# A change to a kernel

A Trainium2 kernel in raw Bass. Each change is traced through the code before it is run; then its result is given, and at the end why.

## The inputs

From the reference program:

~~~python
kernel_name = 'mk_adj_resnorm_d2_adj_r2_edbdba'
_drawn_inputs = setup_inputs
def setup_inputs(seed: int=0):
    np.random.seed(seed)
    _w = jnp.asarray
    def _rec_inputs():
        import jax
        import jax.numpy as jnp
        _gk = jax.random.key(seed)
        x = -0.0005207 + 1.001 * jax.random.normal(jax.random.fold_in(_gk, 1), (8192, 128), jnp.float32)
        _a = jax.random.bernoulli(jax.random.fold_in(_gk, 2), 0.000488281, (8192, 8192))
        _a = jnp.logical_or(_a, jnp.swapaxes(_a, -1, -2))
        _a = jnp.logical_or(_a, jnp.eye(8192, dtype=bool))
        adj = _a.astype(jnp.int32)
        return (x, adj)
    x, adj = _rec_inputs()
    def _L0_gnn_setup():
        import jax, jax.numpy as jnp
        import numpy as np
        ALPHA = 0.2
        MASK_VAL = -9000000000000000.0
        key = jax.random.key(seed)
        k1, k2, k3, k4 = jax.random.split(key, 4)
        N, Fin, Fout = (4096, 128, 128)
        h = jax.random.normal(k1, (N, Fin), dtype=jnp.float32)
        adj = jax.random.randint(k2, (N, N), 0, 2, dtype=jnp.int32)
        W = jax.random.normal(k3, (Fin, Fout), dtype=jnp.float32) * 0.06
        a = jax.random.normal(k4, (2 * Fout, 1), dtype=jnp.float32) * 0.06
        return {'h': h, 'adj': adj, 'W': W, 'a': a}
    _L0_gnn_all = _L0_gnn_setup()
    _L0_gnn_in = {k: v for k, v in _L0_gnn_all.items() if k in ('W', 'a')}
    del _L0_gnn_all
    def _L1_gnn_setup():
        import jax, jax.numpy as jnp
        import numpy as np
        N = 8192
        F_IN = 128
        F_OUT = 128
        key = jax.random.key(seed)
        k1, k2, k3 = jax.random.split(key, 3)
        x = jax.random.normal(k1, (N, F_IN), dtype=jnp.float32)
        adj = jax.random.randint(k2, (N, N), 0, 2, dtype=jnp.int32)
        stdv = np.sqrt(6.0 / (2 * F_IN + F_OUT)).astype(np.float32)
        weight = jax.random.uniform(k3, (2 * F_IN, F_OUT), dtype=jnp.float32, minval=-stdv, maxval=stdv)
        bias = jnp.zeros((F_OUT,), dtype=jnp.float32)
        return {'x': x, 'adj': adj, 'weight': weight, 'bias': bias}
    _L1_gnn_all = _L1_gnn_setup()
    _L1_gnn_in = {k: v for k, v in _L1_gnn_all.items() if k in ('weight', 'bias')}
    del _L1_gnn_all
    return {'x': x, 'adj': adj, 'L0_gnn_W': _L0_gnn_in['W'], 'L0_gnn_a': _L0_gnn_in['a'], 'L1_gnn_weight': _L1_gnn_in['weight'], 'L1_gnn_bias': _L1_gnn_in['bias']}
def setup_inputs(seed=0):
    import zlib
    import numpy as np
    out = dict(_drawn_inputs(seed))
    spreads = {'L1_gnn_bias': (0.0, 0.1)}
    factors = {}
    for name, (base, spread) in spreads.items():
        noise = np.random.default_rng([zlib.crc32(name.encode()), seed]).standard_normal(out[name].shape)
        drawn = base * np.exp(spread * noise) if base else spread * noise
        out[name] = jnp.asarray(drawn.astype(out[name].dtype))
    for name, factor in factors.items():
        out[name] = (out[name] * factor).astype(out[name].dtype)
    return out
~~~

## The kernel

This version passes the check below. Parts that the changes do not touch are left out, as marked.

~~~python
from contextlib import ExitStack
import concourse.bass as bass
from concourse import mybir
ALU = mybir.AluOpType
ACT = mybir.ActivationFunctionType
AX = mybir.AxisListType
F32 = mybir.dt.float32
BF16 = mybir.dt.bfloat16
F16 = mybir.dt.float16
F8 = mybir.dt.float8e4
U16 = mybir.dt.uint16
I32 = mybir.dt.int32
P = 128
# ... lines 14 to 18 left out
UNIT = 16
HALF = 8
MASK_SLOTS = 8
EDGE_SLOTS = 4
# ... lines 23 to 32 left out
ALPHA = 0.2
def adj_resnorm_kernel(nc, x, adj, w0, a0, w1, b1, consts, out):
    N, F = x.shape
    NG = N // GROUP
    NJ = N // P
    UPG = NJ // UNIT
    FD = F + 1
# ... lines 40 to 46 stand in the diff
    wh_dram = nc.dram_tensor("wh_rows", [N, F], F32, kind="Internal").ap()
    x1_dram = nc.dram_tensor("x1_rows", [N, F], F32, kind="Internal").ap()
    parts_dram = nc.dram_tensor("x1_parts", [N, ROW], F16, kind="Internal").ap()
    ctx = ExitStack()
    with ctx:
        def sb(name, shape, dt):
            return ctx.enter_context(nc.sbuf_tensor(name, shape, dt))
        def sem(name):
            return ctx.enter_context(nc.semaphore(name))
        words = sb("words", [P, NG, NJ * WPG], U16)
        factors = sb("factors", [P, 2, NJ, ROW], F16)
        adj_ring = sb("adj_ring", [P, ADJ_SLOTS, TPG, COLS], I32)
        edge_ring = sb("edge_ring", [P, EDGE_SLOTS, UNIT, P], U16)
# ... lines 60 to 63 left out
        cols = sb("cols", [P, 12, NJ], F32)
        one = sb("one", [P, 24], F32)
        mean_row = sb("mean_row", [P, FD], F32)
# ... lines 67 to 75 left out
        wh_top = sb("wh_top", [P, NX], F32)
        x_sums = sb("x_sums", [P, NX], F32)
# ... lines 78 to 81 left out
        s_col, t_col, t_big, e_col, f_col, u_col, v_col, y_col, uy_col, vy_col, e_den, f_den = \
            (cols[:, k, :] for k in range(12))
        t_max, _, wh_max, wh_one, neg_t, neg_ft, inv_wh, scale_e, ones, sum_x = (one[:, k:k + 1] for k in range(10))
        t_max, t_spread = top_low[:, 2:3], wide_one[:, 7:8]
        half_max, row_max, neg_max, half_sum, row_sum = (wide_one[:, a:b] for a, b in ((0, 2), (2, 3), (3, 4), (4, 6), (6, 7)))
        minus_half, inv_den, flag, var_eps, rstd, minus_mean, shift = (one[:, k:k + 2] for k in range(10, 24, 2))
        nd = row_sums[:, :, 0:FD]
        hidden = row_sums[:, :, 0:F]
        scaled = row_sums[:, :, FD:FD + F]
        exp_in = part_sums[:, :, 0:F]
        wh = words[:, NG // 2:, :].rearrange("p g w -> p (g w)").bitcast(F32)[:, 0:NJ * F]\
            .rearrange("p (j f) -> p j f", f=F)
        early = words[:, 2:NG // 2, :].rearrange("p g w -> p (g w)").bitcast(F32)
        sizes, at, early_of = dict(product=3 * UNIT * F, wq=F + 2, w_turn=P, a_sb=2,
                                   s_turn=P, sum_xb=P), 0, {}
# ... lines 97 to 106 stand in the diff
        ring_1_bytes = ring_1.bitcast(F8)
        turned = level_ring[:, 0, :, :].rearrange("p j r -> p (j r)").bitcast(F32)[:, 0:2 * TPG * P]
        acc = [ctx.enter_context(nc.psum_tensor(f"acc{k}", [P, 512], F32)) for k in range(2 * TPG)]
# ... lines 110 to 116 stand in the diff
        parts_in = [sem(f"parts_in{k}") for k in range(NJ // HALF)]
# ... lines 118 to 131 stand in the diff
        pos_copied, neg_added, nd_ok, flag_ok, full_ok, inv_den_ok, hidden_ok, exp_in_ok, exp_ok, elu_ok = (
            sem(n) for n in "pos_copied neg_added nd_ok flag_ok full_ok inv_den_ok hidden_ok exp_in_ok exp_ok elu_ok".split())
        y_ok, stats_ok, mv_ok, var_ok, rstd_ok, minus_ok, shift_ok, x1_ok, high_part, low_part = (
            sem(n) for n in "y_ok stats_ok mv_ok var_ok rstd_ok minus_ok shift_ok x1_ok high_part low_part".split())
        fill_ok, relu_ok, scaled_ok = sem("fill_ok"), sem("relu_ok"), sem("scaled_ok")
        (low_ok, spread_ok, wide_ok, wh_saved, wh_out, w_t_in, w_wh_in, w_adj_in, w_x_in, w_stored, w_parts_in, w_step,
         w_max, w_exp, w_turned, w_copied, w_sum, w_hidden, w_elu_in, w_elu, w_y, w_stats, w_mv, w_var, w_rstd, w_x1, w_high,
         w_low, w_masks) = (sem(n) for n in (
            "low_ok spread_ok wide_ok wh_saved wh_out w_t_in w_wh_in w_adj_in w_x_in w_stored w_parts_in w_step "
            "w_max w_exp w_turned w_copied w_sum w_hidden w_elu_in w_elu w_y w_stats w_mv w_var w_rstd w_x1 w_high "
            "w_low w_masks").split())
        mask1_ok, mask1_used, acc1_done, copied1, nd1_ok, inv1_ok, mean1_ok, turned1, turned1_ok, proj1_ok, xb1_ok = (
            sem(n) for n in ("mask1_ok mask1_used acc1_done copied1 nd1_ok inv1_ok mean1_ok turned1 turned1_ok "
                             "proj1_ok xb1_ok").split())
        y1_ok, stats1_ok, mv1_ok, var1_ok, rstd1_ok, out_ok = (
            sem(n) for n in "y1_ok stats1_ok mv1_ok var1_ok rstd1_ok out_ok".split())
        x_tiles = x.rearrange("(j p) f -> p j f", p=P)
# ... lines 149 to 154 left out
        s_rows = s_dram[0:NJ, :].rearrange("(g j) p -> g (j p)", g=NG)
        t_row_dram = s_dram[NJ:2 * NJ, :].rearrange("j p -> (j p)")
# ... lines 157 to 167 left out
        edge_bytes = edge_ring[:, :, :, :].bitcast(F8).rearrange("p s j (r b) -> p s j b r", b=TPG)
# ... lines 169 to 176 left out
        def _(sp):
            def load_adj(g, c):
                sp.wait_ge(packed, UPG * g + c + 1)
                sp.dma_start(adj_ring[:, c % ADJ_SLOTS, :, :], adj_tiles[g, :, :, c * COLS:(c + 1) * COLS])\
                    .then_inc(adj_in[c % ADJ_SLOTS], 16)
            def load_s(g, slot):
                sp.dma_start(s_row[:, slot, :], s_rows[g, :].partition_broadcast(P)).then_inc(s_row_in[slot], 16)
# ... lines 184 to 191 left out
                sp.dma_start(rows_x[:, :, :], x_rows[g]).then_inc(rows_in, 16)
            sp.sem_inc(packed, ADJ_SLOTS)
# ... lines 194 to 207 stand in the diff
            sp.dma_start(bias_row[:, :], b1.partition_broadcast(P)).then_inc(bias_in, 16)
            sp.wait_ge(s_turn_ok, 1)
# ... lines 210 to 216 left out
            with sp.If(wide > 0):
                sp.dma_start(wh_dram.rearrange("(j p) f -> p j f", p=P), wh).then_inc(wh_out, 16)
                sp.wait_ge(wh_out, 16)
            sp.sem_inc(wh_saved, 1)
            def group(g, slot, first=False, adj_next=True, s_next=True):
                if adj_next:
                    for c in range(UPG):
# ... lines 224 to 231 left out
            with sp.Fori(0, NG // 2 - 2) as n:
# ... lines 233 to 253 left out
            with sp.If(wide > 0):
                for k in range(NJ // HALF):
                    sp.wait_ge(parts_in[k], 16)
                sp.wait_ge(mask1_ok, UPG)
# ... lines 258 to 262 left out
                with sp.Fori(0, NJ) as i:
# ... lines 264 to 268 left out
                sp.wait_ge(w_stored, 32 * (NJ + 1))
                sp.dma_start(factors[:, 0, :, :], parts_tiles).then_inc(w_parts_in, 16)
# ... lines 271 to 276 left out
            with sp.Fori(1, NG) as g:
# ... lines 278 to 284 left out
        def _(pool):
            pool.memset(minus_half, -0.5).then_inc(half_ok, 1)
            pool.wait_ge(t_top_ok, 1)
            pool.wait_ge(low_ok, 2)
# ... lines 289 to 314 stand in the diff
                pool.tensor_scalar(var_eps, mv[:, :, 1], EPS, None, ALU.add).then_inc(var_sem, TPG)
                pool.wait_ge(var_sem, n)
                pool.tensor_tensor(rstd, var_eps, minus_half, ALU.pow).then_inc(rstd_sem, TPG)
            def softmax_rows(g):
                pool.wait_ge(half_ok, 1)
                pool.wait_ge(neg_added, TPG * (g + 1))
                pool.tensor_tensor(nd, nd, row_sums[:, :, FD:ROW], ALU.add).then_inc(nd_ok, 1)
                for b in range(TPG):
                    pool.wait_ge(mean_ok, 1)
                    pool.wait_ge(flag_ok, g + 1)
                    pool.tensor_scalar(part_sums[:, b, 0:FD], mean_row[:, :], flag[:, b:b + 1], None, ALU.mult)\
                        .then_inc(fill_ok, 1)
                pool.wait_ge(fill_ok, TPG * (g + 1))
                pool.tensor_tensor(nd, nd, part_sums[:, :, 0:FD], ALU.add).then_inc(full_ok, 1)
                for b in range(TPG):
                    pool.wait_ge(half_ok, 1)
                    pool.wait_ge(inv_den_ok, g + 1)
                    pool.tensor_scalar(hidden[:, b, :], hidden[:, b, :], inv_den[:, b:b + 1], wh_one,
                                       ALU.mult, ALU.mult).then_inc(hidden_ok, 1)
# ... lines 334 to 338 left out
                pool.tensor_scalar(hidden, hidden, 0.0, -1.0, ALU.max, ALU.add).then_inc(relu_ok, 1)
            def elu_and_residual(g, first=False):
                pool.wait_ge(relu_ok, g + 1)
                pool.wait_ge(exp_ok, g + 1)
                pool.tensor_tensor(hidden, hidden, exp_in, ALU.add).then_inc(elu_ok, 1)
# ... lines 344 to 347 left out
                pool.tensor_tensor(rows_y[:, :, :], hidden, rows_x[:, :, :], ALU.add).then_inc(y_ok, 1)
            def scale_and_shift(g):
                inverse_deviation(TPG * (g + 1), mv_ok, var_ok, rstd_ok)
                pool.tensor_scalar(minus_mean, mv[:, :, 0], -1.0, None, ALU.mult).then_inc(minus_ok, TPG)
                pool.wait_ge(minus_ok, TPG * (g + 1))
                pool.wait_ge(rstd_ok, TPG * (g + 1))
                pool.tensor_tensor(shift, minus_mean, rstd, ALU.mult).then_inc(shift_ok, TPG)
            def low_parts(g):
                pool.wait_ge(half_ok, 1)
                pool.wait_ge(x1_ok, TPG * (g + 1))
                pool.tensor_scalar(scaled, rows_y[:, :, :], X_SCALE, None, ALU.mult).then_inc(scaled_ok, 1)
                pool.wait_ge(scaled_ok, g + 1)
                pool.wait_ge(high_part, g + 1)
                pool.tensor_tensor(parts[:, :, FD:FD + F], scaled, parts[:, :, 0:F], ALU.subtract).then_inc(low_part, 1)
# ... lines 362 to 368 left out
            with pool.Fori(1, NG - 1) as g:
                output_0(g)
            scale_and_shift(NG - 1)
            with pool.If(is_wide(pool) > 0):
                with pool.Fori(TPG, TPG * NJ + 1, TPG) as n:
                    inverse_deviation(n, w_mv, w_var, w_rstd)
            with pool.Fori(TPG, TPG * NG + 1, TPG) as n:
                inverse_deviation(n, mv1_ok, var1_ok, rstd1_ok)
        @block.scalar
        def _(act):
            act.wait_ge(consts_in, 16)
            act.activation(pack_w[:, :], consts_sb[:, P:P + WPT], ACT.Copy).then_inc(pack_w_ok, 1)
            act.wait_ge(w0_turned, 1)
# ... lines 382 to 401 stand in the diff
            copy_words(0, 1)
# ... lines 403 to 411 stand in the diff
                    act.wait_ge(mask_used, 8 * g + h + 1)
                    act.sem_inc(slot_free, 1)
# ... lines 414 to 418 left out
            def copy_positive(g, first=False):
                if not first:
                    act.wait_ge(elu_ok, g)
                for b in range(TPG):
                    act.wait_ge(acc_done, 3 * g + 2 * b + 1)
                    act.activation(part_sums[:, b, :], acc[2 * b][:, 0:ROW], ACT.Copy,
                                   scale=u_col[:, bass.ds(TPG * g + b, 1)]).then_inc(pos_copied, 1)
            def exponential(g):
                act.wait_ge(exp_in_ok, g + 1)
                act.activation(exp_in, exp_in, ACT.Exp).then_inc(exp_ok, 1)
            def high_parts(g, first=False):
# ... lines 430 to 434 left out
                act.activation(parts[:, :, 0:F], rows_y[:, :, :], ACT.Copy, scale=X_SCALE).then_inc(high_part, 1)
            def next_words(g, c, last=False):
                if not (last and c >= 2):
                    copy_words(g + c // 2, (c + 2) % UPG)
# ... lines 439 to 445 left out
            def group(g, slot, loads, second=False, last=False):
                act.wait_ge(s_row_in[slot], 16 * loads)
                for h in range(8):
                    scores(g, slot, h)
                    if second and h == UPG + 1:
                        act.wait_ge(wh_saved, 1)
                        act.wait_ge(e_low_ok, UPG)
                        act.wait_ge(f_low_ok, UPG)
                    if h % 2:
                        next_words(g, h // 2, last)
# ... lines 456 to 458 left out
                        exponential(g - 1)
                    if h == 6:
# ... lines 461 to 475 stand in the diff
                group(2 * n, 0, n + 1)
                group(2 * n + 1, 1, n + 1)
            group(NG - 2, 0, NG // 2)
            group(NG - 1, 1, NG // 2, last=True)
# ... lines 480 to 483 left out
            with act.If(is_wide(act) > 0):
                with act.Fori(0, NJ) as i:
                    act.wait_ge(w_max, i + 2)
                    for k in range(2):
                        act.activation(prob[k], prob[k], ACT.Exp, bias=neg_max, accum_out=half_sum[:, k:k + 1])\
                            .then_inc(w_exp, 1)
                    for q in range(NX):
                        act.wait_ge(w_turned, NX * i + q + 1)
                        act.wait_ge(w_sum, NX * i + q + 1)
                        act.activation(prob_t[q % 2], turn_ps[q % 2][:, :], ACT.Copy).then_inc(w_copied, 1)
                    act.wait_ge(w_elu_in, i + 1)
                    act.activation(mean_row[:, 0:F], mean_row[:, 0:F], ACT.Exp).then_inc(w_elu, 1)
                    act.wait_ge(w_x1, i + 1)
                    act.activation(parts[:, 0, 0:F], rows_y[:, 0, :], ACT.Copy, scale=X_SCALE).then_inc(w_high, 1)
            def copy_sums(g, first=False):
# ... lines 499 to 503 left out
                act.activation(part_sums[:, 0, :], acc[0][:, 0:ROW], ACT.Copy).then_inc(copied1, 1)
                act.wait_ge(mask1_used, UPG * (g + 1) + RING_1)
                act.activation(part_sums[:, 1, :], acc[1][:, 0:ROW], ACT.Copy).then_inc(copied1, 1)
            def copy_turned_1(g, first=False):
# ... lines 508 to 510 left out
                act.activation(turned, turn_ps[0][:, :], ACT.Copy).then_inc(turned1_ok, 1)
            copy_sums(0, True)
            copy_turned_1(0, True)
            with act.Fori(1, NG) as g:
# ... lines 515 to 517 left out
        def _(pe):
# ... lines 519 to 522 left out
            pe.transpose(turn_ps[0][:, 0:P], wq[:, 0:F], ident).then_inc(w0_turned, 1)
            pe.wait_ge(w_turn_ok, 1)
            pe.wait_ge(a0_in, 16)
# ... lines 526 to 554 stand in the diff
                    pe.wait_ge(words_ok, UPG * g + c - 1)
            def pack(c):
                for j in range(UNIT):
                    for t in range(TPG):
                        low_bytes = adj_ring[:, c % ADJ_SLOTS, t, j * P:(j + 1) * P].bitcast(F8)\
                            .rearrange("p (c b) -> p c b", b=4)[:, :, 0]
# ... lines 561 to 574 stand in the diff
            pack(1)
            pe.wait_ge(sum_xb_ok, 1)
            pe.matmul(turn_ps[1][:, 0:F], sum_xb, wq[:, 0:F], start=True, stop=True).then_inc(mean_made, 1)
            for c in range(2, UPG):
                packable(0, c)
                pack(c)
            def multiply(g, h, factors_in=False, first=False):
                pe.wait_ge(mask_ok, 8 * g + h + 1)
                pe.sem_inc(masks_there, 1)
                for a in range(2 * TPG):
                    b, neg = a // 2, a % 2
                    if factors_in and a < 2:
                        pe.wait_ge((e_low_ok, f_low_ok)[neg], h // 2 + 1)
# ... lines 588 to 590 left out
                    for j in range(HALF):
# ... lines 592 to 594 left out
                        m = pe.matmul(acc[a][:, 0:ROW], mask, factors[:, neg, jj, :],
                                      start=(jj == 0), stop=(jj == NJ - 1))
# ... lines 597 to 599 left out
            def group(g, first=False, last=False):
                for c in range(UPG):
# ... lines 602 to 607 left out
            pe.wait_ge(den_hi_ok, 4)
# ... lines 609 to 612 left out
            with pe.If(is_wide(pe) > 0):
# ... lines 614 to 616 left out
                def wide_turn(i, q):
                    pe.wait_ge(w_copied, NX * i + q + 1)
# ... lines 619 to 623 left out
                with pe.Fori(0, NJ) as i:
                    pe.wait_ge(w_exp, 2 * i + 2)
                    pe.wait_ge(w_hidden, i + 1)
                    for q in range(NX):
                        wide_turn(i, q)
                        pe.wait_ge(w_copied, NX * i + q + 3)
# ... lines 630 to 634 left out
                pe.wait_ge(w_masks, UPG)
            def multiply_1(g, c, first=False):
                pe.wait_ge(mask1_ok, UPG * g + c + 1)
# ... lines 638 to 662 left out
            def project(g, first=False):
# ... lines 664 to 666 left out
                for b in range(TPG):
                    for k in range(2):
                        m = pe.matmul(turn_ps[1][:, b * F:(b + 1) * F],
# ... lines 670 to 672 left out
            def group_1(g, first=False, second=False):
                for c in range(UPG):
# ... lines 675 to 682 left out
            with pe.Fori(2, NG) as g:
# ... lines 684 to 687 left out
        def _(dve):
            dve.memset(ones, 1.0).then_inc(ones_ok, 1)
# ... lines 690 to 711 stand in the diff
            dve.tensor_reduce(wh_one, wh_top[:, :], AX.X, ALU.max).then_inc(wh_one_ok, 1)
            dve.tensor_scalar(t_big, t_col, -BIG, None, ALU.mult).then_inc(t_big_ok, 1)
            dve.wait_ge(x_t_ok, NX)
            dve.tensor_reduce(sum_x, x_sums[:, :], AX.X, ALU.add).then_inc(sum_x_ok, 1)
            dve.wait_ge(sum_x_ok, 1)
            dve.tensor_scalar(sum_xb, ident, 0.0, sum_x, ALU.mult, ALU.add).then_inc(sum_xb_ok, 1)
# ... lines 718 to 730 stand in the diff
            dve.reciprocal(inv_wh, wh_one).then_inc(inv_ok, 1)
            dve.wait_ge(inv_ok, 1)
# ... lines 733 to 746 stand in the diff
                for k in bits:
                    to = dst[:, :, k * WPG:(k + 1) * WPG]
# ... lines 749 to 753 left out
            def masks(g, c, output=None, second=False):
                dve.wait_ge(mask_used, 8 * g + 2 * c + 2)
                dve.wait_ge(words_ok, UPG * g + c + 1)
                if output == "sums":
                    add_negative(g - 1, second)
                unpack(g, c, edge_ring, c % EDGE_SLOTS, range(0, 6))
                if output == "sums":
                    find_empty(g - 1)
                unpack(g, c, edge_ring, c % EDGE_SLOTS, range(6, 8)).then_inc(unpacked, 1)
# ... lines 763 to 765 left out
                elif output == "statistics":
# ... lines 767 to 772 left out
            def negative(g, c, k):
                dve.wait_ge(unpacked, UPG * g + c + 1)
                dve.wait_ge(score_ok, 8 * g + 2 * c + k + 1)
                level = level_ring[:, (2 * c + k) % MASK_SLOTS, :, :]
                dve.tensor_tensor(level, level, edge_ring[:, c % EDGE_SLOTS, k * HALF:(k + 1) * HALF, :],
                                  ALU.bitwise_and).then_inc(neg_ready, 1)
            def positive(g, c, k):
                dve.wait_ge(neg_ready, 8 * g + 2 * c + k + 1)
# ... lines 781 to 791 stand in the diff
                for b in range(TPG):
                    dve.wait_ge(pos_copied, TPG * g + b + 1)
# ... lines 794 to 797 left out
                    dve.scalar_tensor_tensor(out=row_sums[:, b, :], in0=acc[2 * b + 1][:, 0:ROW],
                                             scalar=v_col[:, bass.ds(TPG * g + b, 1)], in1=part_sums[:, b, :],
                                             op0=ALU.mult, op1=ALU.add).then_inc(neg_added, 1)
# ... lines 801 to 806 left out
            def statistics(g, stats_sem, rows_ok=None):
                dve.wait_ge(y_ok if rows_ok is None else rows_ok, g + 1)
# ... lines 809 to 816 left out
            def normalise(g, rstd_sem, done):
                dve.wait_ge(rstd_sem, TPG * (g + 1))
                for b in range(TPG):
                    dve.tensor_scalar(rows_y[:, b, :], rows_y[:, b, :], mv[:, b, 0:1], rstd[:, b:b + 1],
                                      ALU.subtract, ALU.mult).then_inc(done, 1)
            def group(g, second=False):
                masks(g, 0)
                masks(g, 1, "sums", second)
# ... lines 825 to 832 stand in the diff
            dve.wait_ge(exp_cols_ok, 4)
            dve.wait_ge(mean_ok, 1)
            dve.wait_ge(one_row_ok, 1)
            group(1, second=True)
            with dve.Fori(2, NG - 1) as g:
                group(g)
            group(NG - 1)
            def masks_1(g, c):
                dve.wait_ge(mask1_used, UPG * g + c + 1)
                unpack(g, c, ring_1, c).then_inc(mask1_ok, 1)
            def means_1(g, first=False):
# ... lines 844 to 846 left out
                dve.tensor_tensor(nd, part_sums[:, :, 0:FD], part_sums[:, :, FD:ROW], ALU.add).then_inc(nd1_ok, 1)
# ... lines 848 to 850 left out
                for b in range(TPG):
                    dve.tensor_scalar(hidden[:, b, :], hidden[:, b, :], inv_den[:, b:b + 1], 1.0 / X_SCALE,
                                      ALU.mult, ALU.mult).then_inc(mean1_ok, 1)
            def add_bias(g, first=False):
# ... lines 855 to 857 left out
                dve.tensor_tensor(rows_y[:, :, :], rows_x[:, :, :], bias_row[:, :].unsqueeze(1).to_broadcast([P, TPG, F]),
                                  ALU.add).then_inc(xb1_ok, 1)
            def output_1(g):
                dve.wait_ge(xb1_ok, g + 1)
                dve.wait_ge(proj1_ok, g + 1)
                dve.tensor_tensor(rows_y[:, :, :], turn_ps[1][:, 0:TPG * F].rearrange("p (b f) -> p b f", b=TPG),
                                  rows_y[:, :, :], ALU.add).then_inc(y1_ok, 1)
# ... lines 865 to 867 left out
            def finish_layer_0():
                add_negative(NG - 1)
                dve.wait_ge(neg_added, TPG * NG)
                dve.tensor_tensor(nd, nd, row_sums[:, :, FD:ROW], ALU.add).then_inc(nd_ok, 1)
# ... lines 872 to 879 left out
                for b in range(TPG):
                    dve.tensor_scalar(hidden[:, b, :], hidden[:, b, :], inv_den[:, b:b + 1], wh_one,
                                      ALU.mult, ALU.mult).then_inc(hidden_ok, 1)
# ... lines 883 to 890 left out
                dve.scalar_tensor_tensor(out=rows_y[:, :, :], in0=hidden, scalar=-1.0, in1=rows_x[:, :, :],
                                         op0=ALU.add, op1=ALU.add).then_inc(y_ok, 1)
# ... lines 893 to 895 left out
                dve.scalar_tensor_tensor(out=parts[:, :, FD:FD + F], in0=rows_y[:, :, :], scalar=X_SCALE,
                                         in1=parts[:, :, 0:F], op0=ALU.mult, op1=ALU.subtract).then_inc(low_part, 1)
# ... lines 898 to 900 left out
            def wide_tile(i):
# ... lines 902 to 908 left out
                dve.wait_ge(w_sum, NX * i + 2)
# ... lines 910 to 919 left out
                dve.tensor_scalar(neg_max, row_max, -1.0, None, ALU.mult).then_inc(w_max, 1)
# ... lines 921 to 923 left out
                dve.wait_ge(w_sum, NX * (i + 1) + 2)
                dve.tensor_scalar(hidden[:, 0, :], acc[0][:, 0:F], row_sum, None, ALU.mult).then_inc(w_hidden, 1)
# ... lines 926 to 932 left out
                dve.scalar_tensor_tensor(out=rows_y[:, 0, :], in0=hidden[:, 0, :], scalar=-1.0, in1=rows_x[:, 0, :],
                                         op0=ALU.add, op1=ALU.add).then_inc(w_y, 1)
# ... lines 935 to 989 left out
~~~

## The check

Each version is built for the chip and then run in the instruction-level simulator with its race detector on. The run must end, and the outputs must be finite and agree with the reference within bounds. A version can fail by a data race, a semaphore race, a deadlock, NaN or inf, wrong values, a read of memory that it has not written, or a refusal by the build. The simulator fills memory that was never written with NaN and refuses most reads of bytes that still belong to an earlier tile.

## Change 1, to the kernel above

~~~diff
--- before.py
+++ after.py
@@ -40,7 +40,6 @@
     ROW = 2 * FD
     XB = 4
     NX = NJ // XB
-    X_SLOTS = 4
     COLS = UNIT * P
     WPU = UNIT * WPG
     s_dram = nc.dram_tensor("s_and_t", [2 * NJ, P], F32, kind="Internal").ap()
@@ -97,10 +96,13 @@
         for name, size in sizes.items():
             early_of[name] = early[:, at:at + size]
             at += size
-        product = early_of["product"].rearrange("p (k j f) -> p k j f", k=3, f=F)
-        x_in = factors[:, 1, :, :].rearrange("p j r -> p (j r)").bitcast(F32)[:, 0:X_SLOTS * XB * F]\
-            .rearrange("p (k j f) -> p k j f", k=X_SLOTS, f=F)
-        x_t = product[:, 2, 0:2 * XB, :].rearrange("p (k j) f -> p k (j f)", k=2)
+        early_products = early_of["product"].rearrange("p (k j f) -> p k j f", k=3, f=F)
+        late_product = edge_ring[:, 2:4, :, :].rearrange("p s j r -> p (s j r)").bitcast(F32)\
+            .rearrange("p (j f) -> p j f", f=F)
+        product = [early_products[:, k, :, :] if k < 3 else late_product for k in (0, 1, 2, 3, 0, 1, 2, 0)]
+        x_in = factors[:, 1, :, :].rearrange("p j r -> p (j r)").bitcast(F32)[:, 0:NJ * F]\
+            .rearrange("p (k j f) -> p k j f", k=NX, f=F)
+        x_t = early_products[:, 2, 0:2 * XB, :].rearrange("p (k j) f -> p k (j f)", k=2)
         wq, w_turn, a_sb, s_turn, sum_xb = (early_of[n] for n in ("wq", "w_turn", "a_sb", "s_turn", "sum_xb"))
         ring_1 = adj_ring[:, :, :, :].rearrange("p s t c -> p (s t c)").bitcast(U16)[:, 0:RING_1 * UNIT * P]\
             .rearrange("p (s j r) -> p s j r", s=RING_1, j=UNIT)
@@ -110,7 +112,7 @@
         pack_ps = [ctx.enter_context(nc.psum_tensor(f"pack_ps{k}", [P, 512], F32)) for k in range(2)]
         turn_ps = [ctx.enter_context(nc.psum_tensor(f"turn_ps{k}", [P, 512], F32)) for k in range(2)]
         consts_in, w0_in, a0_in, w1_in, bias_in = (sem(n) for n in "consts_in w0_in a0_in w1_in bias_in".split())
-        x_in_sem = [sem(f"x_in{k}") for k in range(X_SLOTS)]
+        x_in_sem = [sem(f"x_in{k}") for k in range(NX // 2)]
         adj_in = [sem("adj_in0"), sem("adj_in1")]
         s_row_in = [sem("s_row_in0"), sem("s_row_in1")]
         rows_in, rows1_in = sem("rows_in"), sem("rows1_in")
@@ -118,14 +120,14 @@
         s_out, x1_out, parts_out, y_out = (sem(n) for n in "s_out x1_out parts_out y_out".split())
         pack_w_ok, ones_ok, half_ok, tail_ok = (sem(n) for n in "pack_w_ok ones_ok half_ok tail_ok".split())
         w0_turned, w_turn_ok, wa_made, wa_ok = (sem(n) for n in "w0_turned w_turn_ok wa_made wa_ok".split())
-        x_turned, x_t_ok, wh_made, wh_ok, top_ok = (sem(n) for n in "x_turned x_t_ok wh_made wh_ok top_ok".split())
+        x_turned, x_t_ok, wh_made, wh_ok, wh_half_ok, top_ok = (sem(n) for n in "x_turned x_t_ok wh_made wh_ok wh_half_ok top_ok".split())
         s_turned, s_turn_ok, sum_x_ok, sum_xb_ok = (sem(n) for n in "s_turned s_turn_ok sum_x_ok sum_xb_ok".split())
         mean_made, mean_ok, one_row_ok = (sem(n) for n in "mean_made mean_ok one_row_ok".split())
         t_top_ok, t_max_ok, wh_one_ok, wh_max_ok = (sem(n) for n in "t_top_ok t_max_ok wh_one_ok wh_max_ok".split())
         neg_ok, y_ok_col, uy_ok, exp_cols_ok, t_big_ok = (sem(n) for n in "neg_ok y_col_ok uy_ok exp_cols_ok t_big_ok".split())
         guard_ok, inv_ok, scale_ok, den_ok, den_hi_ok = (sem(n) for n in "guard_ok inv_ok scale_ok den_ok den_hi_ok".split())
-        ef_ok, product_ok, high_ok, e_low_ok, f_low_ok = (
-            sem(n) for n in "ef_ok product_ok high_ok e_low_ok f_low_ok".split())
+        ef_ok, product_ok, product_dve_ok, high_ok, e_low_ok, f_low_ok = (
+            sem(n) for n in "ef_ok product_ok product_dve_ok high_ok e_low_ok f_low_ok".split())
         packed, words_ok, unpacked = (sem(n) for n in "packed words_ok unpacked".split())
         score_ok, mask_ok, mask_used, acc_done, neg_ready = (sem(n) for n in "score_ok mask_ok mask_used acc_done neg_ready".split())
         slot_free, masks_there, sums_read = (sem(n) for n in "slot_free masks_there sums_read".split())
@@ -194,14 +196,10 @@
             sp.dma_start(consts_sb[:, :], consts).then_inc(consts_in, 16)
             sp.dma_start(wq[:, 0:F], w0).then_inc(w0_in, 16)
             sp.dma_start(a_sb, a0.rearrange("(k f) o -> f (k o)", k=2), allow_slow_non_contiguous=True).then_inc(a0_in, 16)
-            for k in range(X_SLOTS):
-                sp.dma_start(x_in[:, k], x_tiles[:, XB * k:XB * (k + 1), :]).then_inc(x_in_sem[k], 16)
+            for k in range(NX // 2):
+                sp.dma_start(x_in[:, 2 * k:2 * k + 2].rearrange("p k j f -> p (k j) f"),
+                             x_tiles[:, 2 * XB * k:2 * XB * (k + 1), :]).then_inc(x_in_sem[k], 16)
             load_adj(0, 0)
-            with sp.Fori(1, NX // X_SLOTS) as n:
-                for k in range(X_SLOTS):
-                    sp.wait_ge(x_turned, X_SLOTS * (n - 1) + k + 1)
-                    sp.dma_start(x_in[:, k], x_tiles[:, bass.ds(XB * (X_SLOTS * n + k), XB), :])\
-                        .then_inc(x_in_sem[k], 16)
             load_adj(0, 1)
             load_adj(0, 2)
             sp.dma_start(w1_sb[:, :, :], w1.rearrange("(k f) o -> f k o", k=2)).then_inc(w1_in, 16)
@@ -289,26 +287,19 @@
             pool.partition_all_reduce(top_low[:, 2:4], top_low[:, 0:2], P, bass.bass_isa.ReduceOp.max).then_inc(t_max_ok, 1)
             pool.wait_ge(wh_one_ok, 1)
             pool.partition_all_reduce(wh_max, wh_one, P, bass.bass_isa.ReduceOp.max).then_inc(wh_max_ok, 1)
-            def make_product(n):
+            def make_product(n, slot_free=None):
                 c, k = n // 2, n % 2
                 js = slice(c * UNIT, (c + 1) * UNIT)
-                if n >= 3:
-                    pool.wait_ge((e_low_ok, f_low_ok)[(n - 3) % 2], (n - 3) // 2 + 1)
-                pool.tensor_tensor(product[:, n % 3, :, :], wh[:, js, :],
+                if slot_free is not None:
+                    pool.wait_ge(slot_free, 1)
+                pool.tensor_tensor(product[n], wh[:, js, :],
                                    (e_col, f_col)[k][:, js].unsqueeze(2).to_broadcast([P, UNIT, F]), ALU.mult)\
                     .then_inc(product_ok, 1)
-            def low_of_f(c):
-                js = slice(c * UNIT, (c + 1) * UNIT)
-                pool.wait_ge(high_ok, 2 * c + 2)
-                pool.tensor_tensor(factors[:, 1, js, FD:FD + F], product[:, (2 * c + 1) % 3, :, :],
-                                   factors[:, 1, js, 0:F], ALU.subtract).then_inc(f_low_ok, 1)
             pool.wait_ge(ef_ok, 2)
-            make_product(0)
-            for c in range(UPG):
-                make_product(2 * c + 1)
-                if c < UPG - 1:
-                    make_product(2 * c + 2)
-                low_of_f(c)
+            make_product(2)
+            make_product(3)
+            make_product(4, e_low_ok)
+            make_product(5, f_low_ok)
             def inverse_deviation(n, mv_sem, var_sem, rstd_sem):
                 pool.wait_ge(half_ok, 1)
                 pool.wait_ge(mv_sem, n)
@@ -382,20 +373,25 @@
             act.activation(w_turn, turn_ps[0][:, 0:P], ACT.Copy).then_inc(w_turn_ok, 1)
             act.wait_ge(wa_made, 1)
             act.activation(wq[:, F:F + 2], turn_ps[1][:, 0:2], ACT.Copy).then_inc(wa_ok, 1)
-            def copy_turned(n, first=False):
-                for k in range(2):
-                    act.wait_ge(x_turned, 2 * n + k + 1)
-                    if not first:
-                        act.wait_ge(wh_made, 2 * n + k - 1)
-                    act.activation(x_t[:, k, :], turn_ps[k][:, :], ACT.Copy,
-                                   accum_out=x_sums[:, bass.ds(2 * n + k, 1)]).then_inc(x_t_ok, 1)
+            def copy_turned(k):
+                act.wait_ge(x_turned, k + 1)
+                if k >= 2:
+                    act.wait_ge(wh_made, k - 1)
+                act.activation(x_t[:, k % 2, :], turn_ps[k % 2][:, :], ACT.Copy, accum_out=x_sums[:, k:k + 1])\
+                    .then_inc(x_t_ok, 1)
+            def copy_wh_half(k):
+                act.wait_ge(wh_made, k + 1)
+                bank = acc[2 * (k % 2) + 1][:, 0:2 * (F + 2)].rearrange("p (j f) -> p j f", j=2)
+                act.activation(wh[:, XB * k + 2:XB * k + 4, :], bank[:, :, 0:F], ACT.Copy).then_inc(wh_half_ok, 1)
             def copy_words(g, c):
                 act.wait_ge(packed, UPG * g + c + 1 + ADJ_SLOTS)
                 act.activation(words[:, g, c * WPU:(c + 1) * WPU], pack_ps[c % 2][:, 0:WPU], ACT.Copy)\
                     .then_inc(words_ok, 1)
-            copy_turned(0, True)
-            with act.Fori(1, NX // 2) as n:
-                copy_turned(n)
+            copy_turned(0)
+            for k in range(1, NX):
+                copy_turned(k)
+                copy_wh_half(k - 1)
+            copy_wh_half(NX - 1)
             act.wait_ge(s_turned, 1)
             act.activation(s_turn, turn_ps[0][:, 0:P], ACT.Copy).then_inc(s_turn_ok, 1)
             copy_words(0, 0)
@@ -403,9 +399,6 @@
             act.wait_ge(neg_ok, 2)
             act.activation(e_col, t_col, ACT.Exp, bias=neg_t).then_inc(exp_cols_ok, 1)
             act.activation(f_col, t_col, ACT.Exp, bias=neg_ft, scale=ALPHA).then_inc(exp_cols_ok, 1)
-            act.wait_ge(uy_ok, 2)
-            act.activation(u_col, uy_col, ACT.Exp).then_inc(exp_cols_ok, 1)
-            act.activation(v_col, vy_col, ACT.Exp).then_inc(exp_cols_ok, 1)
             act.wait_ge(t_big_ok, 1)
             def scores(g, slot, h, first=False):
                 if not (first and h < MASK_SLOTS):
@@ -461,15 +454,22 @@
                         normalise(g - 1, second)
                     if h == 7:
                         high_parts(g - 1, second)
-            act.wait_ge(s_row_in[0], 16)
             for c in range(UPG):
+                for k in range(2):
+                    if c == 0 or c == UPG - 1:
+                        act.wait_ge(product_dve_ok, (0 if c == 0 else 2) + k + 1)
+                    else:
+                        act.wait_ge(product_ok, 2 * (c - 1) + k + 1)
+                    act.activation(factors[:, k, c * UNIT:(c + 1) * UNIT, 0:F], product[2 * c + k], ACT.Copy)\
+                        .then_inc(high_ok, 1)
+                if c == 0:
+                    act.wait_ge(s_row_in[0], 16)
                 for h in (2 * c, 2 * c + 1):
                     scores(0, 0, h, True)
-                for k in range(2):
-                    act.wait_ge(product_ok, 2 * c + k + 1)
-                    act.activation(factors[:, k, c * UNIT:(c + 1) * UNIT, 0:F], product[:, (2 * c + k) % 3, :, :],
-                                   ACT.Copy)\
-                        .then_inc(high_ok, 1)
+                if c == 0:
+                    act.wait_ge(uy_ok, 2)
+                    act.activation(u_col, uy_col, ACT.Exp).then_inc(exp_cols_ok, 1)
+                    act.activation(v_col, vy_col, ACT.Exp).then_inc(exp_cols_ok, 1)
                 next_words(0, c)
             group(1, 1, 1, second=True)
             with act.Fori(1, NG // 2 - 1) as n:
@@ -526,29 +526,24 @@
             pe.matmul(turn_ps[1][:, 0:2], w_turn, a_sb, start=True, stop=True).then_inc(wa_made, 1)
             pe.wait_ge(wa_ok, 1)
             pe.wait_ge(ones_ok, 1)
-            def turn_x(n, k, first=False):
-                pe.wait_ge(x_in_sem[k], 16 * (n + 1))
-                if not first:
-                    pe.wait_ge(x_t_ok, X_SLOTS * n + k - 1)
+            def turn_x(k):
+                if k % 2 == 0:
+                    pe.wait_ge(x_in_sem[k // 2], 16)
+                if k >= 2:
+                    pe.wait_ge(x_t_ok, k - 1)
                 for j in range(XB):
                     m = pe.transpose(turn_ps[k % 2][:, j * P:(j + 1) * P], x_in[:, k, j, :], ident)
                 m.then_inc(x_turned, 1)
-            def make_wh(n, k, first=False):
-                pe.wait_ge(x_t_ok, X_SLOTS * n + k + 1)
-                if not first:
-                    pe.wait_ge(wh_ok, X_SLOTS * n + k - 1)
+            def make_wh(k):
+                pe.wait_ge(x_t_ok, k + 1)
+                if k >= 2:
+                    pe.wait_ge(wh_ok, k - 1)
+                    pe.wait_ge(wh_half_ok, k - 1)
                 for j in range(XB):
                     o = (j % 2) * (F + 2)
                     m = pe.matmul(acc[2 * (k % 2) + j // 2][:, o:o + F + 2], x_t[:, k % 2, j * P:(j + 1) * P], wq,
                                   start=True, stop=True)
                 m.then_inc(wh_made, 1)
-            def wh_steps(n, first=False, last=False):
-                for k in range(X_SLOTS):
-                    if k + 1 < X_SLOTS:
-                        turn_x(n, k + 1, first and k == 0)
-                    elif not last:
-                        turn_x(n + 1, 0)
-                    make_wh(n, k, first and k < 2)
             def packable(g, c, first=False):
                 pe.wait_ge(adj_in[c % ADJ_SLOTS], 16 * (UPG // ADJ_SLOTS * g + c // ADJ_SLOTS + 1))
                 if not first:
@@ -561,14 +556,15 @@
                         words_t = pack_ps[c % 2][:, j * WPG:(j + 1) * WPG].rearrange("p (w t) -> p w t", t=TPG)[:, :, t]
                         m = pe.matmul(words_t, low_bytes, pack_w[:, :], start=True, stop=True)
                 m.then_inc(packed, 1)
-            turn_x(0, 0, True)
-            wh_steps(0, first=True)
-            with pe.Fori(1, NX // X_SLOTS - 1) as n:
-                wh_steps(n)
-            pe.wait_ge(pack_w_ok, 1)
-            packable(0, 0, first=True)
-            pack(0)
-            wh_steps(NX // X_SLOTS - 1, last=True)
+            turn_x(0)
+            for k in range(NX):
+                if k + 1 < NX:
+                    turn_x(k + 1)
+                make_wh(k)
+                if k == NX - 2:
+                    pe.wait_ge(pack_w_ok, 1)
+                    packable(0, 0, first=True)
+                    pack(0)
             pe.wait_ge(wh_ok, NX)
             pe.transpose(turn_ps[0][:, 0:P], cols[:, 0:2, :].rearrange("p k j -> p (k j)"), ident).then_inc(s_turned, 1)
             packable(0, 1, first=True)
@@ -690,22 +686,28 @@
             dve.memset(mean_row[:, F:FD], 1.0).then_inc(one_row_ok, 1)
             dve.memset(parts[:, :, F:FD], 1.0).then_inc(tail_ok, 1)
             dve.memset(parts[:, :, ROW - 1:ROW], 0.0).then_inc(tail_ok, 1)
-            def copy_wh(n, k):
-                dve.wait_ge(wh_made, 2 * n + k + 1)
+            def copy_wh(k):
+                dve.wait_ge(wh_made, k + 1)
+                j0 = XB * k
+                banks = [acc[2 * (k % 2) + half][:, 0:2 * (F + 2)].rearrange("p (j f) -> p j f", j=2) for half in range(2)]
+                dve.tensor_copy(wh[:, j0:j0 + 2, :], banks[0][:, :, 0:F])
                 for half in range(2):
-                    bank = acc[2 * k + half][:, 0:2 * (F + 2)].rearrange("p (j f) -> p j f", j=2)
-                    j0 = 2 * XB * n + XB * k + 2 * half
-                    dve.tensor_copy(wh[:, bass.ds(j0, 2), :], bank[:, :, 0:F])
-                    d = dve.tensor_copy(cols[:, 0:2, bass.ds(j0, 2)], bank[:, :, F:F + 2].rearrange("p j k -> p k j"))
+                    d = dve.tensor_copy(cols[:, 0:2, j0 + 2 * half:j0 + 2 * half + 2],
+                                        banks[half][:, :, F:F + 2].rearrange("p j k -> p k j"))
                 d.then_inc(wh_ok, 1)
-                dve.wait_ge(wh_ok, 2 * n + k + 1)
-                dve.tensor_reduce(wh_top[:, bass.ds(2 * n + k, 1)], wh[:, bass.ds(2 * XB * n + XB * k, XB), :], AX.XY,
+            def largest_wh(k):
+                dve.wait_ge(wh_ok, k + 1)
+                dve.wait_ge(wh_half_ok, k + 1)
+                dve.tensor_reduce(wh_top[:, k:k + 1], wh[:, XB * k:XB * (k + 1), :], AX.XY,
                                   ALU.max, apply_absolute_value=True).then_inc(top_ok, 1)
-            with dve.Fori(0, NX // 2) as n:
-                for k in range(2):
-                    copy_wh(n, k)
+            copy_wh(0)
+            for k in range(1, NX):
+                copy_wh(k)
+                largest_wh(k - 1)
+            dve.wait_ge(wh_ok, NX)
             dve.tensor_reduce(top_low[:, 0:1], t_col, AX.X, ALU.max).then_inc(t_top_ok, 1)
             dve.tensor_reduce(top_low[:, 1:2], t_col, AX.X, ALU.min).then_inc(low_ok, 1)
+            largest_wh(NX - 1)
             dve.wait_ge(low_ok, 1)
             dve.tensor_scalar(top_low[:, 1:2], top_low[:, 1:2], -1.0, None, ALU.mult).then_inc(low_ok, 1)
             dve.wait_ge(top_ok, NX)
@@ -718,13 +720,9 @@
             dve.wait_ge(t_max_ok, 1)
             dve.tensor_scalar(neg_t, t_max, -1.0, None, ALU.mult).then_inc(neg_ok, 1)
             dve.tensor_scalar(neg_ft, t_max, -ALPHA, None, ALU.mult).then_inc(neg_ok, 1)
-            dve.tensor_scalar(y_col, s_col, t_max, None, ALU.add).then_inc(y_ok_col, 1)
             dve.tensor_scalar(t_spread, t_max, top_low[:, 3:4], None, ALU.add).then_inc(spread_ok, 1)
             dve.wait_ge(spread_ok, 1)
             dve.tensor_scalar(wide_flag[:, :], t_spread, WIDEST, None, ALU.is_gt).then_inc(wide_ok, 1)
-            dve.wait_ge(y_ok_col, 1)
-            dve.tensor_scalar(uy_col, y_col, 1.0 - ALPHA, 0.0, ALU.mult, ALU.min).then_inc(uy_ok, 1)
-            dve.tensor_scalar(vy_col, y_col, ALPHA - 1.0, 0.0, ALU.mult, ALU.min).then_inc(uy_ok, 1)
             dve.wait_ge(wh_max_ok, 1)
             dve.tensor_scalar(wh_one, wh_max, 1e-30, None, ALU.max).then_inc(guard_ok, 1)
             dve.wait_ge(guard_ok, 1)
@@ -733,14 +731,29 @@
             dve.tensor_scalar(scale_e, inv_wh, E_SCALE, None, ALU.mult).then_inc(scale_ok, 1)
             dve.wait_ge(exp_cols_ok, 2)
             dve.wait_ge(scale_ok, 1)
-            for k, (col, den) in enumerate(((e_col, e_den), (f_col, f_den))):
+            for col, den in ((e_col, e_den), (f_col, f_den)):
                 dve.tensor_scalar(den, col, E_SCALE, None, ALU.mult).then_inc(den_ok, 1)
-                dve.wait_ge(den_ok, k + 1)
+                dve.tensor_scalar(col, col, scale_e, None, ALU.mult).then_inc(ef_ok, 1)
+            def make_product(n):
+                c, k = n // 2, n % 2
+                js = slice(c * UNIT, (c + 1) * UNIT)
+                dve.wait_ge(ef_ok, k + 1)
+                dve.tensor_tensor(product[n], wh[:, js, :],
+                                  (e_col, f_col)[k][:, js].unsqueeze(2).to_broadcast([P, UNIT, F]), ALU.mult)\
+                    .then_inc(product_dve_ok, 1)
+            make_product(0)
+            make_product(1)
+            dve.tensor_scalar(y_col, s_col, t_max, None, ALU.add).then_inc(y_ok_col, 1)
+            dve.wait_ge(den_ok, 2)
+            for k, den in enumerate((e_den, f_den)):
                 dve.tensor_copy(factors[:, k, :, F], den).then_inc(den_hi_ok, 1)
-                dve.wait_ge(den_hi_ok, 2 * k + 1)
+            dve.wait_ge(y_ok_col, 1)
+            dve.tensor_scalar(uy_col, y_col, 1.0 - ALPHA, 0.0, ALU.mult, ALU.min).then_inc(uy_ok, 1)
+            dve.tensor_scalar(vy_col, y_col, ALPHA - 1.0, 0.0, ALU.mult, ALU.min).then_inc(uy_ok, 1)
+            dve.wait_ge(den_hi_ok, 2)
+            for k, den in enumerate((e_den, f_den)):
                 dve.tensor_tensor(factors[:, k, :, ROW - 1], den, factors[:, k, :, F], ALU.subtract)\
                     .then_inc(den_hi_ok, 1)
-                dve.tensor_scalar(col, col, scale_e, None, ALU.mult).then_inc(ef_ok, 1)
             def unpack(g, c, ring, slot, bits=range(BITS // 2)):
                 src = words[:, g, c * WPU:(c + 1) * WPU].rearrange("p (j w) -> p j w", j=UNIT)
                 dst = ring[:, slot, :, :]
@@ -781,11 +794,12 @@
                 edges = edge_ring[:, c % EDGE_SLOTS, k * HALF:(k + 1) * HALF, :]
                 dve.tensor_tensor(edges, edges, level_ring[:, (2 * c + k) % MASK_SLOTS, :, :], ALU.bitwise_xor)\
                     .then_inc(mask_ok, 1)
-            def low_of_e(c):
+            def low_of(n, done):
+                c, k = n // 2, n % 2
                 js = slice(c * UNIT, (c + 1) * UNIT)
-                dve.wait_ge(high_ok, 2 * c + 1)
-                dve.tensor_tensor(factors[:, 0, js, FD:FD + F], product[:, 2 * c % 3, :, :], factors[:, 0, js, 0:F],
-                                  ALU.subtract).then_inc(e_low_ok, 1)
+                dve.wait_ge(high_ok, n + 1)
+                dve.tensor_tensor(factors[:, k, js, FD:FD + F], product[n], factors[:, k, js, 0:F], ALU.subtract)\
+                    .then_inc(done, 1)
             def add_negative(g, first=False):
                 if not first:
                     dve.wait_ge(low_part, g)
@@ -825,8 +839,13 @@
                 masks(g, 2, "statistics")
                 masks(g, 3)
             for c in range(UPG):
+                low_of(2 * c, e_low_ok)
+                low_of(2 * c + 1, f_low_ok)
+                if c == 2:
+                    dve.wait_ge(e_low_ok, 3)
+                    make_product(6)
+                    make_product(7)
                 masks(0, c)
-                low_of_e(c)
             dve.wait_ge(mean_made, 1)
             dve.tensor_scalar(mean_row[:, 0:F], turn_ps[1][:, 0:F], 1.0 / N, inv_wh, ALU.mult, ALU.mult)\
                 .then_inc(mean_ok, 1)
~~~

### Trace

1. Hunks in order.
   - `X_SLOTS` goes.
   - `product` becomes a list of eight views, over three early buffers plus `late_product` in `edge_ring` slots 2 and 3. `x_in` holds all of x in `factors[:, 1]`, and `x_t` keeps its bytes.
   - `x_in_sem` has NX//2 entries. `wh_half_ok` and `product_dve_ok` are added.
   - SP issues eight x loads with no reuse.
   - Pool makes products 2 to 5 only, and `low_of_f` goes.
   - ACT unrolls `copy_turned`, adds `copy_wh_half`, moves the u and v exponentials, and puts the high copies before the scores.
   - PE unrolls `turn_x` and `make_wh`, with `pack(0)` at k = 14.
   - DVE splits `copy_wh` and `largest_wh`, moves y/u/v, splits the den writes, makes products 0, 1, 6, 7, and runs `low_of` for both signs before `masks(0, c)`.

2. Sizes. N = 8192, so NJ = 64, NX = 16, UPG = 4. `factors[:, 1]` has 64·258·2 = 33024 bytes, or 8256 F32, and `x_in` needs 8192. Two `edge_ring` slots have 2·16·128·2 = 8192 bytes, or 2048 F32, which is one [16, 128] product. The early allocation is unchanged. No buffer grows. Six semaphores are added, and the printed names total about 150, against the 256 on the core, of which some are reserved.

3. x loads and turns. Load k fills `x_in[:, 2k:2k+2]`, merged into eight contiguous tiles, and raises its own semaphore once to 16. `turn_x(k)` waits `x_in_sem[k // 2]` at even k, and odd k follows on the same queue. `turn_x(15)` is covered by load 7. `load_adj(0, 0)` and `(0, 1)` need `packed` 1 and 2, which `sp.sem_inc(packed, ADJ_SLOTS)` gives. Chunk 2 needs `pack(0)`, which waits only for `pack_w_ok` and chunk 0. Closed.

4. The PE and ACT pipeline: is there a cycle or an early overwrite?
   - k = 0: PE turns 0 and 1, and `make_wh(0)` needs `x_t_ok` 1. ACT does `copy_turned(0)`, `copy_turned(1)`, then half 0 at `wh_made` 1.
   - k = 2: `turn_x(3)` needs `x_t_ok` 2. `make_wh(2)` needs `x_t_ok` 3, `wh_ok` 1 and `wh_half_ok` 1. ACT does half 0 before `copy_turned(2)`, which needs `wh_made` 1. No cycle.
   - k = 15: `make_wh(15)` needs `wh_ok` 14 and `wh_half_ok` 14, so half 13, the last user of its bank, is done.
   - `turn_x(k)` waits for the copy of k-2, and `copy_turned(k)` for `make_wh(k-2)`.

   All reuse distances are two. Closed by `pe.wait_ge(wh_half_ok, k - 1)` beside the `wh_ok` wait.

5. Both readers of the wh banks. After `wh_made` k+1, ACT reads `acc[2*(k%2)+1]` columns 0:128 of each block. DVE reads bank 0's wh, then the two score columns of bank 0, then those of bank 1. Can ACT and DVE be in bank 1 at once? No semaphore orders them. The Trainium skill's PSUM page says a ScalarE read and a VectorE read of one bank and quadrant at once collide on the chip, even at disjoint columns, so on silicon this is a real exposure.

   As data, both are reads, and PE's next write waits for both. By the VectorE page's cycle table, DVE spends about (120+256)/0.96 = 390 ns on bank 0 before the small copies, while ACT needs about (172+256)/1.2 = 357 ns for bank 1. An ACT that starts on time has left before DVE arrives. ACT may still be in a `copy_turned` of 512 elements and start late, so overlap remains possible. Whether the check's detector counts read against read is not settled by any printed line. This stays open as a possible B.

6. `wh` and its maximum. DVE writes tiles 4k, 4k+1 and ACT 4k+2, 4k+3, so all 64 are covered. `largest_wh(k)` waits `wh_ok` and `wh_half_ok` at k+1. The sixteenth call comes after the t reductions, which wait `wh_ok` NX. `top_ok` reaches 16. DVE has thus passed `wh_half_ok` 16 before `ef_ok`, so Pool's `ef_ok` 2 wait covers ACT's half too. The later `multiply` into `acc` waits `mask_ok` from DVE, after ACT's last half. Closed.

7. Columns and den. `tensor_scalar(den, col, ...)` is followed by an in-place scale of `col` with the `den_ok` wait gone. Could the second write reach the first's reads? ScalarE, VectorE and GpSimd queues are strict FIFO, and the VectorE page has the next op wait until the pipe drains, unless it is not held. That page's exception concerns a read after a write, while this is a write after a read. A held-order exemption exists there too, but the later write also passes the same pipeline behind the earlier read of each element. RAW on `den` is covered by `den_ok` 2, on `factors[..., F]` by `den_hi_ok` 2, on the scaled columns by `ef_ok` k+1, and on y by `y_ok_col`. The total of `den_hi_ok` is still 4.

8. Does anything overwrite x too early? `factors[:, 1]` is written first by the den copies and ACT's high copies. DVE earlier waited `x_t_ok` NX, after every transpose. ACT waited every `x_turned`. `product[2]` lies on `x_t`; Pool writes it after `ef_ok` 2, which follows all `wh_ok`. Closed.

9. Product counts and slots.
   - ACT c = 0 waits `product_dve_ok` 1, 2; c = 1 waits `product_ok` 1, 2; c = 2 waits 3, 4; c = 3 waits `product_dve_ok` 3, 4. Pool gives four and DVE four.
   - n = 4 reuses buffer 0 after `e_low_ok` 1, that is `low_of(0)`. n = 5 reuses buffer 1 after `f_low_ok` 1.
   - n = 6 reuses buffer 2 after DVE's own `low_of(2)`, which waited for ACT by `high_ok` 3.
   - n = 7 reuses buffer 0 after `e_low_ok` 3, that is `low_of(4)`.
   - `low_of(6)` reads DVE's own write, and `high_ok` 7 implies `product_dve_ok` 3.

   Each of `e_low_ok` and `f_low_ok` has one incrementing engine and reaches 4.

10. Product 3 in `edge_ring`. Pool writes slots 2 and 3, and `masks(0, 0)` and `(0, 1)` unpack slots 0 and 1. Could `masks(0, 2)` overwrite it early? `low_of(3)` waits `high_ok` 4, so ACT has read it, and it stands before `masks(0, 2)` on DVE. Closed by the order in the `for c` loop together with DVE's own `unpacked` wait in `masks(0, 1)`, which covers `low_of(3)`'s read.

11. The new order in group 0: can it deadlock? DVE c = 0 needs ACT's c = 0 highs, which need products 0 and 1 made before. ACT then scores, takes u and v (`uy_ok` is produced before the loop) and copies words (0, 2). DVE c = 1 needs high 3, after that copy; `pack(2)` runs before any multiply. Pool's product 4 needs only `low_of(0)`. DVE c = 2 runs 4 and 5, then makes 6 and 7, before ACT needs them. DVE c = 3 needs high 7, after `next_words(0, 2)`, which needs PE's first pack of group 1. The PE lines around that pack are left out. The earlier ACT order also put that copy before scores 6 and 7, which `negative(0, 3, k)` in that unit waits for. No added cycle shows.

12. The early words. Group 2's chunk 0 lies on buffer 0 and is copied in `group(1)` at h = 5, after `e_low_ok` and `f_low_ok` reach UPG, hence after `low_of(7)`. Closed.

13. Weighing. Counts, slots and waits close, and the arithmetic is the same products split between engines. The riskiest new data access is product 3 under `edge_ring`, closed by `low_of(2 * c + 1, f_low_ok)` ahead of `masks(0, c)` and the `unpacked` wait in it. What stays open is step 5, two unordered reads of one bank. It damages nothing as a data dependency and is probably staggered in time. A pass is the more likely result, with B as the main alternative.

Verdict before the run: it passes the check (chance of passing: 69 in 100).

### Result

The version failed with a data race.

~~~text
PsumBankConflict: PSUM bank conflict (core 0): Activation READ(acc1) and the earlier DVE READ(acc1) both use PSUM bank 1, partitions 0-31, and nothing orders them: the earlier instruction is DVE instruction #7 and engine Activation is only synchronized with DVE instructions through #1.
Prior Instruction I-3828 : DVE TensorCopy out=[dt.float32@cols_set+2:[[768, 128], [64, 2], [1, 2]]] in=[dt.float32@acc1_set+128:[[512, 128], [1, 2], [130, 2]]]  update:S[wh_ok]++1
Current Instruction I-566 : ACT Activation wait:S[wh_made]>=1 out=[dt.float32@words_set+8448:[[16384, 128], [1, 256]]] in=[dt.float32@acc1_set:[[512, 128], [130, 2], [1, 128]], 0, 1, 0] func=ActivationFunctionType.Copy  update:S[wh_half_ok]++1
~~~

## Trying a fix

Step 5 found this fault and left it open. ACT I-566 is `copy_wh_half(0)`, reading `acc1`, bank 1, at `wh_made` 1; DVE I-3828 is `copy_wh(0)`'s last score-column copy there, raising `wh_ok`. A repair that keeps both engines reading the bank must order these two reads for every k, in `acc[1]` and `acc[3]` alike.

~~~diff
--- before.py
+++ after.py
@@ -381,5 +381,5 @@
                     .then_inc(x_t_ok, 1)
             def copy_wh_half(k):
-                act.wait_ge(wh_made, k + 1)
+                act.wait_ge(wh_ok, k + 1)
                 bank = acc[2 * (k % 2) + 1][:, 0:2 * (F + 2)].rearrange("p (j f) -> p j f", j=2)
                 act.activation(wh[:, XB * k + 2:XB * k + 4, :], bank[:, :, 0:F], ACT.Copy).then_inc(wh_half_ok, 1)
~~~

`wh_ok` k+1 follows DVE's last read of the bank and, through DVE's own wait, `make_wh(k)`. DVE returns to that bank only after `wh_made` k+3, which needs `wh_half_ok` k+1. No cycle appears: `copy_wh(k)` needs at most half k-2, through `largest_wh(k-2)`, and counts are unchanged. The remaining risk is a hidden fault further on, such as the in-place scale of `col` without the `den_ok` wait, or left-out lines. A pass is likely. Chance of passing: 82 in 100.

The patched version passed the check.

The run confirms that waiting for `wh_ok` k+1 removes the conflict without a deadlock; the patched version was not run on a chip. The patch cures the fault and keeps the split. It gives up overlap between ACT's half copy and DVE's copies of the same k, the bank 0 `wh` copy included. A `wh_half_ok` wait before DVE's second score copy would keep that one, though no run tested it.

## Why change 1 failed

The PSUM page of the Trainium skill gives the rule: two engines may not access one bank and quadrant at the same time, reads against reads and disjoint columns included. A shared wait for PE's write orders each reader after PE, never one reader against the other.

Before the change only DVE's `copy_wh` read these banks at this stage, so no two engines' reads could meet there.

A chip would be exposed too: by that page overlapping reads raise `PSUM_COLLISION` and mostly return wrong data. Whether they overlap on a given execution is a matter of timing.

The trace in hindsight. Step 5 found the exact pair and wrote "No semaphore orders them", yet left it as an open doubt, and the trace still forecast a pass. Its "Whether the check's detector counts read against read is not settled by any printed line" holds for the printed check, which names only "a data race". The page that the step cites was still reason to forecast a failure, since it counts a ScalarE read against a VectorE read as a conflict.

Its timing escape, "An ACT that starts on time has left before DVE arrives", is no ordering. The step itself grants that ACT may start late. In the code `copy_turned(1)`, a 512-element copy, always precedes `copy_wh_half(0)` on ACT. By the same cycle table it takes about (172+512)/1.2 = 570 ns, so a late start is quite possible.

Step 13's "It damages nothing as a data dependency" sets aside what the page says of colliding reads, which mostly get wrong data.

Step 7's "passes the same pipeline behind the earlier read of each element" is an inference, not a stated rule. The patched version keeps those lines and passed the check.

To carry over. When a change splits the evacuation of one PSUM bank between ScalarE and VectorE, look for semaphore waits that order the two readers against each other, directly or through another engine, wherever they touch the same quadrant of the bank. A common producer wait, disjoint columns or estimated durations do not order them.
